# A change to a kernel

A Trainium2 kernel in raw Bass. Each change is traced through the code before it is run; then its result is given, and at the end why.

## The inputs

The reference program's inputs, by name, type and shape:

~~~text
L0_attn_data: float32 [4, 512, 512]
L0_attn_mask: int32 [512, 512]
L0_attn_weight: float32 [512, 512]
L0_attn_bias: float32 [512]
L0_ffn_c1_w: float32 [16, 512]
L0_ffn_c2_w: float32 [1792, 16]
L0_ffn_w1: float32 [1792, 512]
L0_ffn_w2t: float32 [1792, 512]
L1_attn_Wqkv: float32 [512, 384]
L1_attn_bqkv: float32 [384]
L1_attn_Wo: float32 [128, 512]
L1_attn_bo: float32 [512]
L1_ffn_base_w: float32 [512, 512]
L1_ffn_base_b: float32 [512]
L1_ffn_A: float32 [64, 512]
L1_ffn_B: float32 [16, 512, 64]
L1_ffn_router_w: float32 [16, 512]
~~~

## The kernel

This version passes the check below. Parts that the changes do not touch are left out, as marked.

~~~python
from contextlib import ExitStack
import concourse.bass as bass
import numpy as np
from concourse import mybir
P = 128
BANK = 512
ALU = mybir.AluOpType
ACT = mybir.ActivationFunctionType
AX = mybir.AxisListType
F32 = mybir.dt.float32
F32R = mybir.dt.float32r
BF16 = mybir.dt.bfloat16
# ... lines 13 to 32 left out
    out: bass.AP,
    experts: int,
):
# ... lines 36 to 42 stand in the diff
    SEG = 32
    KD = D // P
    TT = S // P
    CH = B
    PIECES = -(-INTER // BANK)
    PW = [min(BANK, INTER - p * BANK) for p in range(PIECES)]
    KE = E * R // P
# ... lines 50 to 55 left out
    x_rows = x_in.rearrange("b (t p) d -> b p t d", p=P)
# ... lines 57 to 64 left out
    with ctx:
        def sem(name):
            return ctx.enter_context(nc.semaphore(name))
# ... lines 68 to 70 left out
            def take(self, name, shape, dt=F32):
                t = nc.alloc_sbuf_tensor_at(name, shape, dt, offset=self.end)
                size = int(np.prod(shape[1:])) * mybir.dt.size(dt)
                self.end += -(-size // 32) * 32
                return t
        def raw_at(name, shape, offset):
            return nc.alloc_sbuf_tensor_at(name, shape, F32, offset=offset)
        def phase(at):
            return -(-at // BANK) * BANK
        few = Span(-(-nc.sbuf_base // 64) * 64)
        ident = few.take("ident", [P, P])
        ident_bf = few.take("ident_bf", [P, P], BF16)
        restart = few.take("restart", [P, BANK], BF16)
        restart_e = few.take("restart_e", [P, TT * E])
# ... lines 85 to 90 stand in the diff
        comb = few.take("comb", [P, TT, E])
        gate_p = few.take("gate_p", [P, TT, E])
        is_top = few.take("is_top", [P, TT, E])
        top_cnt = few.take("top_cnt", [P, TT, E])
        top_w = few.take("top_w", [P, 2, TT, E])
        row_a = few.take("row_a", [P, TT])
        top_p = few.take("top_p", [P, 2, TT])
        s_max = few.take("s_max", [P, TT])
        s_neg = few.take("s_neg", [P, TT])
        p_sum = few.take("p_sum", [P, TT])
        p_inv = few.take("p_inv", [P, TT])
        seg_top = few.take("seg_top", [P, BANK // SEG])
        both = Span(phase(few.end))
        x_tile = both.take("x_tile", [P, TT, D])
# ... lines 105 to 107 left out
        xT_hi = both.take("xT_hi", [P, KD, S], F32R)
        xT_lo = both.take("xT_lo", [P, KD, S], F32R)
# ... lines 110 to 112 left out
        c1_stack = span_c.take("c1_stack", [P, KD, P], F32R)
        c1_nat = span_c.take("c1_nat", [P, KD, RANK])
        span_s = Span(phase(span_c.end))
        ws_hi = span_s.take("ws_hi", [P, KD, D], F32R)
        ws_raw = raw_at("ws_raw", [P, KD, D], span_s.end)
        ws_lo = span_s.take("ws_lo", [P, KD, D], F32R)
# ... lines 119 to 126 left out
        w1_hi_t = span_1h.take("w1_hi_t", [P, IT, KD, P], F32R)
        span_1l = Span(span_1h.end)
        w1_raw = raw_at("w1_raw", [P, IT, KD, P], span_1l.end)
        w1_lo_t = span_1l.take("w1_lo_t", [P, IT, KD, P], F32R)
# ... lines 131 to 136 left out
        base_hi = next_1h.take("base_hi", [P, KD, D], F32R)
        base_raw = raw_at("base_raw", [P, KD, D], next_1l.end)
        base_lo = next_1l.take("base_lo", [P, KD, D], F32R)
# ... lines 140 to 142 left out
        prod_hi = next_1h.take("prod_hi", [P, KE, S], F32R)
        prod = raw_at("prod", [P, KE, S], next_1l.end)
        prod_lo = next_1l.take("prod_lo", [P, KE, S], F32R)
# ... lines 146 to 148 left out
        b_hi = next_2h.take("b_hi", [P, KE, D], F32R)
        b_raw = raw_at("b_raw", [P, KE, D], next_2l.end)
        b_lo = next_2l.take("b_lo", [P, KE, D], F32R)
        pT_hi = next_2h.take("pT_hi", [P, TT, S], F32R)
        pT_lo = next_2l.take("pT_lo", [P, TT, S], F32R)
# ... lines 154 to 170 left out
        probs = rest_t.take("probs", [P, TT, S])
# ... lines 172 to 175 left out
        v_lo = rest_t.take("v_lo", [P, TT, DH], F32R)
        assert max(phase(max(span_t.end, before_h.end)) + D * 4, rest_t.end) <= nc.sbuf_usable_end
        banks = [ctx.enter_context(nc.psum_tensor(f"bank{i}", [P, BANK], F32)) for i in range(8)]
# ... lines 179 to 185 stand in the diff
        ld_moments = sem("ld_moments")
        ld_res = sem("ld_res")
        st_rows = sem("st_rows")
        ld_c1 = sem("ld_c1")
# ... lines 190 to 192 left out
        ld_w1 = [sem(f"ld_w1_{i}") for i in range(IT)]
# ... lines 194 to 200 left out
        c1_zero = sem("c1_zero")
        c1_hi = sem("c1_hi")
        c1_split = sem("c1_split")
        c2_zero = sem("c2_zero")
        c2_hi = sem("c2_hi")
        c2_split = sem("c2_split")
        ws_hi_done = sem("ws_hi_done")
        ws_split = sem("ws_split")
        w1_hi = sem("w1_hi")
        w1_lo = sem("w1_lo")
        w2_hi = sem("w2_hi")
        w2_lo = sem("w2_lo")
        mask_sum = sem("mask_sum")
        mask_cnt = sem("mask_cnt")
        mask_on = sem("mask_on")
# ... lines 216 to 221 stand in the diff
        xn_ready = sem("xn_ready")
        xT_tr = sem("xT_tr")
        xT_hi_done = sem("xT_hi_done")
# ... lines 225 to 238 left out
        up_done = sem("up_done")
# ... lines 240 to 277 left out
        p_hi_done = sem("p_hi_done")
        p_split = sem("p_split")
# ... lines 280 to 286 left out
        y_read = sem("y_read")
        o_done = sem("o_done")
        o_read = sem("o_read")
        end_y_done = sem("end_y_done")
# ... lines 291 to 298 left out
        def transpose_rows(pe, g, tt):
            pe.wait_ge(xn_ready, g * TT + tt + 1)
# ... lines 301 to 304 left out
        def rows_hi(act, g, tt):
            act.wait_ge(xT_tr, (0 if opens(g) else g - CH + 1) * TT + tt + 1)
            nc.scalar.activation(xT_hi[:, :, tt * P:(tt + 1) * P],
                                 rows_bank(g, tt)[:].rearrange("p (k t) -> p k t", k=KD), ACT.Copy).then_inc(xT_hi_done, 1)
        def rows_lo(dve, g, tt):
            dve.wait_ge(xT_hi_done, g * TT + tt + 1)
            cols = slice(tt * P, (tt + 1) * P)
            nc.vector.tensor_tensor(xT_lo[:, :, cols], rows_bank(g, tt)[:].rearrange("p (k t) -> p k t", k=KD),
                                    xT_hi[:, :, cols].bitcast(F32), ALU.subtract).then_inc(xT_done, 1)
        def rows_stats(dve, g, tt):
            if tt == 0:
                dve.wait_ge(ld_x, g * 16 + 16)
            nc.vector.bn_stats(bn[:, tt, :], x_tile[:, tt, :]).then_inc(stats_in, 1)
        def rows_moments():
            for tt in range(TT):
# ... lines 320 to 341 stand in the diff
            act.wait_ge(xn_ready, g * KD + k + 1)
            nc.scalar.activation(xT_hi[:, k, :], x_tile[:, k, :], ACT.Copy).then_inc(xT_hi_done, 1)
        def turned_lo(dve, g, k):
            dve.wait_ge(xT_hi_done, g * KD + k + 1)
            nc.vector.tensor_tensor(xT_lo[:, k, :], x_tile[:, k, :], xT_hi[:, k, :].bitcast(F32), ALU.subtract).then_inc(xT_done, 1)
        def gate(gp, g, tt):
            gp.wait_ge(silu_done, g * TT + tt + 1)
            nc.gpsimd.tensor_tensor(g_tile[:, tt, :], g_tile[:, tt, :], s_tile[:, tt, :], ALU.mult).then_inc(s_free, 1)
            if tt == 0:
                gp.wait_ge(ld_res, g * 16 + 16)
            gp.wait_ge(s_free, g * TT + tt + 1 + TT)
            nc.gpsimd.tensor_tensor(g_tile[:, tt, :], g_tile[:, tt, :], x_res[:, tt, :], ALU.add).then_inc(rows_done, 1)
        def half(i):
            return slice(i * D // 2, (i + 1) * D // 2)
        def rows(tt):
            return slice(tt * P, (tt + 1) * P)
# ... lines 358 to 361 left out
        def three(dst, pairs, start=True, stop=True):
            mms = [(a, b) for ah, al, bh, bl in pairs for a, b in ((ah, bh), (ah, bl), (al, bh))]
            for n, (a, b) in enumerate(mms):
                last = nc.tensor.matmul(dst, a, b, start=(start and n == 0), stop=(stop and n == len(mms) - 1))
            return last
# ... lines 367 to 369 left out
        c2_f = first[:].bitcast(F32).rearrange("p a t n -> p (a t n)")[:, 0:INTER]
        C2_PARTS = [slice(0, BANK), slice(BANK, INTER)]
        up = [banks[0], banks[1]]
        acc = [banks[2 + tt] for tt in range(TT)]
        sel = banks[6]
        mask_bank = banks[5]
# ... lines 376 to 406 stand in the diff
                sp.dma_start(w2_raw[:, it - 2], w2[it - 2]).then_inc(ld_w2[it - 2], 16)
                if it == 4:
                    sp.dma_start(bias_a[:], b_s0.rearrange("(a n) -> a n", a=1).to_broadcast([P, D])).then_inc(ld_bias, 16)
            def turn(c, p, tt):
                sp.wait_ge(sel_count, c * NSEL + p * TT + tt + 1)
                sp.sem_inc(turns, 1)
                sp.dma_start_transpose(first[:, p % 2, 0:PW[p] // P, rows(tt)], counts[:, tt, 0:PW[p]])\
# ... lines 414 to 417 left out
            def next_b(i):
                part = slice(i * KE // 2, (i + 1) * KE // 2)
                sp.wait_ge(down_done, (CH - 1) * IT + part.stop)
                sp.dma_start(b_raw[:, part, :], lora_b[:, part, :]).then_inc(ld_b[i], 16)
            def next_rows(c, source):
                sp.wait_ge(xT_done, c * TT + TT)
                sp.dma_start(x_tile[:], source).then_inc(ld_x, 16)
                sp.dma_start(x_res[:], x_rows[c]).then_inc(ld_res, 16)
            def next_row(c, tt):
                if tt:
                    sp.wait_ge(stats_in, (c + 1) * TT + tt)
                else:
                    sp.wait_ge(xn_ready, c * TT + TT)
                sp.dma_start(row[:], x_rows[c + 1][:, tt, :]).then_inc(ld_row, 16)
            def moments_out(c):
                sp.wait_ge(rstd_step, c * 2 + 4)
                with nc.allow_non_contiguous_dma(reason="one column for each tile"):
                    sp.dma_start(moments_of[0], mean_var[:, :, 0]).then_inc(st_moments, 16)
                    sp.dma_start(moments_of[1], rstd[:]).then_inc(st_moments, 16)
            def moments_in(c):
                sp.wait_ge(st_moments, c * 32 + 32)
                sp.dma_start(bias_b[:], moments[0:1, :].to_broadcast([P, S])).then_inc(ld_moments, 16)
                sp.dma_start(row[:], moments[1:2, :].to_broadcast([P, S])).then_inc(ld_moments, 16)
            def chunk(c, source, last):
# ... lines 442 to 454 left out
                if last:
                    sp.wait_ge(s_biased, CH * TT)
                    sp.dma_start(bias_a[:], bo.rearrange("(a n) -> a n", a=1).to_broadcast([P, D])).then_inc(ld_bo, 16)
                    sp.wait_ge(xn_ready, CH * TT)
# ... lines 459 to 461 left out
                for tt in range(TT):
# ... lines 463 to 465 left out
                    if last and tt == 0:
                        sp.wait_ge(up_done, (CH - 1) * IT + KD + 1)
# ... lines 468 to 505 left out
            def rows_after(c, source):
                sp.wait_ge(xT_done, (c + CH) * TT + TT)
                sp.dma_start(x_tile[:], source).then_inc(ld_x, 16)
# ... lines 509 to 535 left out
            for i in range(2):
                sp.wait_ge(end_done, i + 1)
                sp.dma_start(out_rows[CH - 1][:, TT - 1, half(i)], g_tile[:, TT - 1, half(i)]).then_inc(st_out, 16)
            sp.wait_ge(st_out, CH * TT * 16 + 16)
        @block.gpsimd
        def _(gp):
            gp.memset(ident[:], 0.0).then_inc(consts_gp, 1)
            gp.memset(ident_bf[:], 0.0).then_inc(consts_gp, 1)
            gp.memset(neg_half[:], -0.5).then_inc(consts_gp, 1)
            gp.memset(eps[:], EPS).then_inc(consts_gp, 1)
            gp.wait_ge(consts_gp, 4)
            for m in (ident, ident_bf):
# ... lines 548 to 554 stand in the diff
            def w2_rest(it):
                gp.wait_ge(w2_hi, it + 1)
                nc.gpsimd.tensor_tensor(w2_lo_t[:, it, :], w2_raw[:, it, :], w2_hi_t[:, it, :].bitcast(F32),
                                        ALU.subtract).then_inc(w2_lo, 1)
            w1_rest(0)
            w1_rest(1)
            gp.wait_ge(c2_split, 2)
            for it in range(2, IT + 2):
                if it == 9:
                    rows_rstd(gp, 1)
# ... lines 565 to 567 left out
            gp.wait_ge(ld_bias, 16)
            nc.gpsimd.tensor_scalar(bias_a[:], bias_a[:], 0.5, 1.0, ALU.mult, ALU.mult).then_inc(half_bias, 1)
            gp.wait_ge(half_bias, 1)
            def head(c):
                for tt in range(TT):
                    gp.wait_ge(s0_read, c * TT + tt + 1)
                    nc.gpsimd.tensor_tensor(s_tile[:, tt, :], s_tile[:, tt, :], bias_a[:], ALU.add).then_inc(s_biased, 1)
            def next_layer():
                gp.wait_ge(wqkv_hi_done, 2)
                for k in range(KD):
                    nc.gpsimd.tensor_tensor(wqkv_lo[:, k, :], wqkv_raw[:, k, :], wqkv_hi[:, k, :].bitcast(F32),
                                            ALU.subtract).then_inc(wqkv_split, 1)
                nc.gpsimd.tensor_tensor(a_lo[:], a_raw[:], a_hi[:].bitcast(F32),
                                        ALU.subtract).then_inc(wqkv_split, 1)
                gp.wait_ge(ld_bo, 16)
                nc.gpsimd.tensor_scalar(bias_a[:], bias_a[:], 0.5, 1.0, ALU.mult, ALU.mult).then_inc(bo_half, 1)
                for k in range(KD):
                    gp.wait_ge(base_hi_done, k + 1)
                    nc.gpsimd.tensor_tensor(base_lo[:, k, :], base_raw[:, k, :], base_hi[:, k, :].bitcast(F32),
                                            ALU.subtract).then_inc(base_split, 1)
                gp.wait_ge(base_hi_done, KD + 1)
                nc.gpsimd.tensor_tensor(wo_lo[:], wo_raw[:], wo_hi[:].bitcast(F32),
                                        ALU.subtract).then_inc(base_split, 1)
            def next_b(ks):
                for k in ks:
                    gp.wait_ge(b_hi_done, k + 1)
# ... lines 594 to 629 left out
        def _(act):
# ... lines 631 to 662 left out
            def next_b(i):
                act.wait_ge(ld_b[i // 2], 16)
                for k in range(2 * i, 2 * i + 2):
                    nc.scalar.activation(b_hi[:, k, :], b_raw[:, k, :], ACT.Copy).then_inc(b_hi_done, 1)
            def body(c, first, last):
                for it in range(IT):
                    act.wait_ge(up_done, c * IT + it + 1)
                    if it:
                        act.wait_ge(h_split, c * IT + it)
                    nc.scalar.activation(h[:], up[it % 2][:], ACT.Relu).then_inc(relu_done, 1)
                    if first:
                        if it == 0:
                            for k in range(KD):
                                act.wait_ge(ws0_masked, k + 1)
                                nc.scalar.activation(ws_hi[:, k, :], ws_raw[:, k, :], ACT.Copy).then_inc(ws_hi_done, 1)
# ... lines 678 to 692 left out
                    nc.scalar.activation(h_hi[:, it % 2, :], h[:], ACT.Copy).then_inc(h_hi_done, 1)
                for tt in range(TT):
                    if last:
                        rows_hi(act, CH, tt)
                    else:
                        turned_hi(act, c + 1, tt)
                    if last and tt % 2:
                        next_b(2 + tt // 2)
                act.wait_ge(down_done, c * IT + IT)
# ... lines 702 to 714 stand in the diff
            t_round(0)
            w1_round(1)
            nc.scalar.activation(c2_stack[:, C2_PARTS[1]], c2_f[:, C2_PARTS[1]], ACT.Copy).then_inc(c2_hi, 1)
# ... lines 718 to 723 left out
            def probs_exp(c, tt):
                act.wait_ge(neg_max, c * TT + tt + 1)
                act.wait_ge(silu_done, (c + CH - 1) * TT + tt + 1)
                nc.scalar.activation(probs[:, tt, :], sc[tt % 2][:], ACT.Exp, bias=s_neg[:, tt:tt + 1], scale=QK_SCALE,
                                     accum_out=p_sum[:, tt:tt + 1]).then_inc(exp_done, 1)
            def prods_hi(c, kt):
                act.wait_ge(prod_done, c * KE + kt + 1)
# ... lines 731 to 737 stand in the diff
            def chunk(c, is_first, last):
                act.wait_ge(proj_done, c * 4 + 1)
                nc.scalar.activation(logits, pj[0][R:R + E, :], ACT.Copy).then_inc(logits_out, 1)
                for j in range(EPT):
                    last_read = nc.scalar.activation(res[j * R:(j + 1) * R, :], pj[0][0:R, :], ACT.Copy)
# ... lines 743 to 747 left out
                for j, src in enumerate((pj[1], sc[0], sc[1])):
                    if j == 2:
                        act.wait_ge(comb_tr, c + 1)
                        nc.scalar.activation(combT[0:E, :], tr[0][0:E, :], ACT.Copy).then_inc(comb_out, 1)
                    act.wait_ge(proj_done, c * 4 + j + 2)
                    nc.scalar.activation(qkv[:, j, :], src[:], ACT.Identity, bias=bqkv_col[:, j:j + 1]).then_inc(proj_read, 1)
                    if j < 2:
                        act.wait_ge(proj_read, c * 4 + j + 2)
                        nc.scalar.activation(qk_hi[:, j, :], qkv[:, j, :], ACT.Copy).then_inc(qk_hi_done, 1)
# ... lines 757 to 772 stand in the diff
                for tt in range(3):
                    gate_tanh(c, tt)
                if not last:
                    for tt in range(TT):
                        rows_hi(act, c + CH + 1, tt)
                    gate_tanh(c, 3)
                else:
                    for i in range(2):
                        act.wait_ge(end_g, i + 1)
                        nc.scalar.activation(probs[:, TT - 1, half(i)], g_tile[:, TT - 1, half(i)], ACT.Tanh,
                                             scale=0.5).then_inc(end_tanh, 1)
            chunk(0, True, False)
            with act.Fori(1, CH - 1) as c:
                chunk(c, False, False)
            chunk(CH - 1, False, True)
# ... lines 788 to 817 stand in the diff
            dve.wait_ge(consts_dve, 7)
            with nc.allow_low_precision(reason="counts of ones"):
                nc.vector.reduce_sum(row_cnt[:, 0:KD * MB].rearrange("p (k n) -> p k n", k=KD),
                                     mask_nat[:].rearrange("p k (n s) -> p k n s", s=SEG), AX.X).then_inc(mask_sum, 1)
            def c2_rest(i):
                dve.wait_ge(c2_hi, i + 1)
                part = c2_stack[2 * Q:3 * Q, C2_PARTS[i]]
                nc.vector.tensor_tensor(part, c2_f[2 * Q:3 * Q, C2_PARTS[i]], part.bitcast(F32),
                                        ALU.subtract).then_inc(c2_split, 1)
            def t_rest(c):
                dve.wait_ge(t_hi, c + 1)
                nc.vector.tensor_tensor(t_stack[Q:2 * Q, :], sel[Q:2 * Q, :], t_stack[Q:2 * Q, :].bitcast(F32),
                                        ALU.subtract).then_inc(t_split, 1)
# ... lines 831 to 843 left out
            def select_count(c, p, tt):
# ... lines 845 to 851 left out
                nc.vector.tensor_tensor_scan(kept[:, tt, 0:PW[p]], restart[:, 0:PW[p]], eq[:, 0:PW[p]], 0.0,
                                             ALU.mult, ALU.add).then_inc(sel_count, 1)
# ... lines 854 to 857 left out
            def body(c, last):
                for it in range(IT):
# ... lines 860 to 870 left out
                    nc.vector.scalar_tensor_tensor(h[:], which, 1.0, h[:], ALU.is_equal, ALU.mult).then_inc(h_masked, 1)
                    if last and IT - 8 <= it < IT - 4:
                        rows_stats(dve, c + 1, it - (IT - 8))
                    if last and it == IT - 4:
                        dve.wait_ge(stats_in, (c + 1) * TT + TT)
                    if not last and it in (1, 2, 3, 4):
# ... lines 877 to 882 stand in the diff
                    nc.vector.tensor_tensor(h_lo[:, it % 2, :], h[:], h_hi[:, it % 2, :].bitcast(F32),
                                            ALU.subtract).then_inc(h_split, 1)
                    if it == 0:
                        select_count(c, 1, 0)
                    if it == (IT - 4 if last else 5):
# ... lines 888 to 897 stand in the diff
                    else:
                        turned_lo(dve, c + 1, tt)
                for tt in range(TT):
                    dve.wait_ge(tanh_done, c * TT + tt + 1)
                    nc.vector.scalar_tensor_tensor(g_tile[:, tt, :], g_tile[:, tt, :], 1.0, acc[tt][:],
                                                   ALU.add, ALU.mult).then_inc(silu_done, 1)
            c2_rest(0)
            t_rest(0)
            dve.wait_ge(mask_cnt, 1)
# ... lines 907 to 920 stand in the diff
            for tt in range(1, TT):
                select(0, 0, tt)
# ... lines 923 to 931 left out
            def route(c):
# ... lines 933 to 961 left out
                step(v.tensor_tensor(top_w[:, 0], top_w[:, 0], top_w[:, 1], ALU.add))
                step(v.scalar_tensor_tensor(comb[:], top_w[:, 0], SCALING, wide(row_a), ALU.mult, ALU.mult))
                assert steps[0] == NROUTE
            def score_peak(c, tt):
# ... lines 966 to 968 left out
                nc.vector.tensor_scalar(s_neg[:, tt:tt + 1], s_max[:, tt:tt + 1], -QK_SCALE, None, ALU.mult).then_inc(neg_max, 1)
            def prods(c, kt):
                dve.wait_ge(ld_spread[kt // KG], c * EPT * 16 + EPT * 16)
# ... lines 972 to 978 stand in the diff
                if tt == 0:
                    dve.wait_ge(g_free, c + CH + 1)
                nc.vector.tensor_tensor(g_tile[:, tt, :], y[tt][:], bias_b[:], ALU.add).then_inc(y_read, 1)
            def s_out(c, tt):
# ... lines 983 to 986 left out
                nc.vector.scalar_tensor_tensor(s_tile[:, tt, :], sc[(tt + 1) % 2][:], p_inv[:, tt:tt + 1], bias_a[:],
                                               ALU.mult, ALU.add).then_inc(o_read, 1)
            def silu(c, tt):
                dve.wait_ge(tanh_done, (c + CH) * TT + tt + 1)
                nc.vector.scalar_tensor_tensor(g_tile[:, tt, :], probs[:, tt, :], 1.0, g_tile[:, tt, :],
                                               ALU.add, ALU.mult).then_inc(silu_done, 1)
            def end_tile(c):
# ... lines 994 to 997 left out
                for i in range(2):
                    g, s, t = g_tile[:, tt, half(i)], s_tile[:, tt, half(i)], probs[:, tt, half(i)]
                    dve.wait_ge(end_y_done, i + 1)
                    nc.vector.tensor_tensor(g, y_end[i][:, half(i)], bias_b[:, half(i)], ALU.add).then_inc(end_g, 1)
                    dve.wait_ge(end_g, i + 1)
                    nc.vector.tensor_tensor(s, s, g, ALU.mult).then_inc(end_gs, 1)
                    dve.wait_ge(end_gs, i + 1)
                    dve.wait_ge(end_tanh, i + 1)
                    nc.vector.scalar_tensor_tensor(g, t, 1.0, s, ALU.add, ALU.mult).then_inc(end_silu, 1)
                    dve.wait_ge(end_silu, i + 1)
                    nc.vector.tensor_tensor(g, g, x_res[:, tt, half(i)], ALU.add).then_inc(end_done, 1)
            def chunk(c, is_first, last):
# ... lines 1010 to 1012 left out
                for j in range(2):
                    dve.wait_ge(qk_hi_done, c * 2 + j + 1)
                    nc.vector.tensor_tensor(qk_lo[:, j, :], qkv[:, j, :], qk_hi[:, j, :].bitcast(F32),
                                            ALU.subtract).then_inc(qk_split, 1)
# ... lines 1017 to 1024 left out
                nc.vector.tensor_tensor(v_lo[:], tr[1][:].rearrange("p (t d) -> p t d", t=TT), v_hi[:].bitcast(F32),
                                        ALU.subtract).then_inc(v_split, 1)
                if not last:
                    dve.wait_ge(stats_in, (c + CH + 1) * TT + TT)
                score_peak(c, 1)
# ... lines 1030 to 1043 stand in the diff
                prods(c, 6)
                prods(c, 7)
                dve.wait_ge(exp_done, c * TT + TT)
                nc.vector.reciprocal(p_inv[:], p_sum[:]).then_inc(inv_step, 1)
                dve.wait_ge(inv_step, c * 2 + 1)
                nc.vector.tensor_scalar(p_inv[:], p_inv[:], 0.5, None, ALU.mult).then_inc(inv_step, 1)
                dve.wait_ge(a_hi_done, c + 1)
                nc.vector.tensor_tensor(at_lo[:], sc[0][:], at_hi[:].bitcast(F32), ALU.subtract).then_inc(a_split, 1)
# ... lines 1052 to 1070 left out
        def _(pe):
# ... lines 1072 to 1095 left out
            def up_product(c, it, early=False):
                if it >= 2:
                    pe.wait_ge(relu_done, c * IT + it - 1)
                elif not early:
                    pe.wait_ge(s0_read, c * TT + TT - 1 + it)
                pe.wait_ge(w1_lo, it + 1)
                three(up[it % 2][:], [(w1_hi_t[:, it, k, :], w1_lo_t[:, it, k, :], xT_hi[:, k, :], xT_lo[:, k, :])
                                      for k in range(KD)]).then_inc(up_done, 1)
# ... lines 1104 to 1153 left out
            def keep_going(n):
                for _ in range(n):
                    nc.tensor.matmul(banks[7][:], restart[:, 0:P], restart[:], start=True, stop=True)
            pe.wait_ge(restart_in, 2)
            keep_going(WARM[0])
            pe.wait_ge(consts_gp, 6)
            for tt in range(TT):
# ... lines 1161 to 1174 stand in the diff
            for tt in range(TT):
                s_product(0, tt, True)
                if tt < TT - 1:
# ... lines 1178 to 1190 left out
            def base(c, tt, k0=0, k1=KD):
                if k0 == 0:
                    pe.wait_ge(y_read, c * TT + tt + 1)
                    if tt < 2:
                        pe.wait_ge(proj_read, c * 4 + tt + 1)
                three(y[tt][:], [(xT_hi[:, k, rows(tt)], xT_lo[:, k, rows(tt)], base_hi[:, k, :], base_lo[:, k, :])
                                     for k in range(k0, k1)], start=(k0 == 0), stop=False)
            def lora(c, tt, k0, k1):
                for k in range(k0, k1):
                    if tt == 0:
                        pe.wait_ge(prod_split, c * KE + k + 1)
                    last = three(y[tt][:], [(prod_hi[:, k, rows(tt)], prod_lo[:, k, rows(tt)], b_hi[:, k, :], b_lo[:, k, :])],
# ... lines 1203 to 1226 stand in the diff
                    pe.wait_ge(o_read, c * TT + TT + tt - 1)
                three(sc[(tt + 1) % 2][:], [(at_hi[:, rows(tt)], at_lo[:, rows(tt)], wo_hi[:], wo_lo[:])]).then_inc(o_done, 1)
            def chunk(c, is_first, last_chunk):
# ... lines 1230 to 1233 left out
                three(pj[0][0:R + E, :], [(a_hi[:, k, :], a_lo[:, k, :], xT_hi[:, k, :], xT_lo[:, k, :])
                                          for k in range(KD)]).then_inc(proj_done, 1)
                for j, dst in enumerate((pj[1], sc[0], sc[1])):
                    if is_first and j == 1:
                        pe.wait_ge(silu_done, CH * TT)
                    if j == 1:
                        pe.wait_ge(o_read, c * TT + TT)
                    d = slice(j * DH, (j + 1) * DH)
# ... lines 1242 to 1249 stand in the diff
                        routed.then_inc(route_in, 1)
                        three(dst[:], parts[2:], start=False).then_inc(proj_done, 1)
                    elif j == 1:
                        three(dst[:], parts).then_inc(proj_done, 1)
                    else:
                        three(dst[:], parts[0:2], stop=False)
                        pe.wait_ge(route_step, c * NROUTE + NROUTE)
                        three(dst[:], parts[2:3], start=False, stop=False)
                        for tt in range(TT):
                            combined = nc.tensor.transpose(tr[0][0:E, rows(tt)], comb[:, tt, :], ident[:])
                        combined.then_inc(comb_tr, 1)
                        three(dst[:], parts[3:], start=False).then_inc(proj_done, 1)
# ... lines 1262 to 1265 left out
                base(c, 0, 0, 1)
                pe.wait_ge(proj_read, c * 4 + 4)
                for tt in range(TT):
                    last = nc.tensor.transpose(tr[1][:, rows(tt)], qkv[:, 2, rows(tt)], ident[:])
                last.then_inc(v_tr, 1)
                scores(c, 1)
                base(c, 0, 1, KD)
                scores(c, 2)
                base(c, 1, 0, 2)
# ... lines 1275 to 1294 stand in the diff
                lora(c, 1, 0, KE)
                project(c, 1)
                lora(c, 2, 0, KE)
                project(c, 2)
                if last_chunk:
# ... lines 1300 to 1302 left out
                else:
                    pe.wait_ge(y_read, c * TT + TT + 2)
# ... lines 1305 to 1316 left out
def kernel(**inputs):
    import concourse.bacc as bacc
    from concourse.bass_utils import run_bass_kernel_spmd
    x, w1, w2 = (np.asarray(inputs[n]) for n in ("L0_attn_data", "L0_ffn_w1", "L0_ffn_w2t"))
    D = x.shape[-1]
# ... lines 1322 to 1327 stand in the diff
    laid = {
        "x": x,
        "x_turned": x.transpose(0, 2, 1).reshape(x.shape[0], KD, P, -1).transpose(0, 2, 1, 3),
        "mask": by_k(np.asarray(inputs["L0_attn_mask"])),
# ... lines 1332 to 1338 stand in the diff
        "bqkv": np.asarray(inputs["L1_attn_bqkv"]),
        "wo": np.asarray(inputs["L1_attn_Wo"]),
        "bo": np.asarray(inputs["L1_attn_bo"]),
        "base_w": by_k(np.asarray(inputs["L1_ffn_base_w"])),
        "base_b": np.asarray(inputs["L1_ffn_base_b"]),
# ... lines 1344 to 1352 left out
    shape = arrays["in_x"].shape
# ... lines 1354 to 1357 left out
~~~

## The check

Each version is built for the chip and then run in the instruction-level simulator with its race detector on. The run must end, and the outputs must be finite and agree with the reference within bounds. A version can fail by a data race, a semaphore race, a deadlock, NaN or inf, wrong values, a read of memory that it has not written, or a refusal by the build. The simulator fills memory that was never written with NaN and refuses most reads of bytes that still belong to an earlier tile.

## Change 1, to the kernel above

~~~diff
--- before.py
+++ after.py
@@ -36,7 +36,7 @@
     B, S, D = x_in.shape
     IT = w1.shape[0]
     INTER = IT * P
-    RANK = c2_w.shape[0]
+    RANK = c1_w.shape[2]
     DH = wo.shape[0]
     E = experts
     R = a_w.shape[2] - E
@@ -85,6 +85,7 @@
         neg_half = few.take("neg_half", [P, TT])
         eps = few.take("eps", [P, TT])
         bn = few.take("bn", [P, TT, 6])
+        shift = few.take("shift", [P, TT])
         mean_var = few.take("mean_var", [P, TT, 2])
         rstd = few.take("rstd", [P, TT])
         bqkv_col = few.take("bqkv_col", [P, 3])
@@ -179,7 +180,7 @@
         consts_gp = sem("consts_gp")
         consts_dve = sem("consts_dve")
         restart_in = sem("restart_in")
-        ld_x_first = sem("ld_x_first")
+        ld_x_first = [sem(f"ld_x_first_{tt}") for tt in range(TT - 1)]
         ld_x = sem("ld_x")
         ld_row = sem("ld_row")
         st_moments = sem("st_moments")
@@ -216,6 +217,9 @@
         ws0_masked = sem("ws0_masked")
         half_bias = sem("half_bias")
         stats_in = sem("stats_in")
+        stats_first = sem("stats_first")
+        neg_mean = sem("neg_mean")
+        rstd_first = sem("rstd_first")
         stats = sem("stats")
         rstd_step = sem("rstd_step")
         shifted = sem("shifted")
@@ -320,22 +324,23 @@
                 last = nc.vector.bn_aggr(mean_var[:, tt, :], bn[:, tt, :])
             last.then_inc(stats, 1)
         def rows_rstd(gp, g):
-            gp.wait_ge(stats, g + 1)
+            gp.wait_ge(stats, g)
             nc.gpsimd.tensor_tensor(rstd[:], mean_var[:, :, 1], eps[:], ALU.add).then_inc(rstd_step, 1)
-            gp.wait_ge(rstd_step, g * 2 + 1)
+            gp.wait_ge(rstd_step, g * 2 - 1)
             nc.gpsimd.tensor_tensor(rstd[:], rstd[:], neg_half[:], ALU.pow).then_inc(rstd_step, 1)
         def rows_norm(dve, g, tts=range(TT)):
-            dve.wait_ge(rstd_step, g * 2 + 2)
+            dve.wait_ge(rstd_step, g * 2)
             for tt in tts:
                 nc.vector.tensor_scalar(x_tile[:, tt, :], x_tile[:, tt, :], mean_var[:, tt, 0:1],
                                         rstd[:, tt:tt + 1], ALU.subtract, ALU.mult).then_inc(xn_ready, 1)
         def turned_stats(dve, g, tt):
             dve.wait_ge(ld_row, ((g - 1) * TT + tt + 1) * 16)
             nc.vector.bn_stats(bn[:, tt, :], row[:]).then_inc(stats_in, 1)
-        def turned_norm(dve, g, k):
+        def turned_shift(dve, g, k):
             dve.wait_ge(ld_moments, g * 2 * 16)
             dve.wait_ge(ld_x, g * 16 + 16)
             nc.vector.tensor_tensor(x_tile[:, k, :], x_tile[:, k, :], bias_b[:], ALU.subtract).then_inc(shifted, 1)
+        def turned_scale(dve, g, k):
             dve.wait_ge(shifted, (g - 1) * KD + k + 1)
             nc.vector.tensor_tensor(x_tile[:, k, :], x_tile[:, k, :], row[:], ALU.mult).then_inc(xn_ready, 1)
         def turned_hi(act, g, k):
@@ -376,31 +381,29 @@
         first_bank = banks[7][:].bitcast(BF16)[:, 0:S]
         first_counts = [counts, first[:, 1]]
         NSEL = PIECES * TT
-        WARM = (28, 4)
+        WARM = (12, 2, 4)
         MB = D // SEG
         logits = qkv[R:R + E, 2, :]
         pj = [banks[0], banks[1]]
         y = [banks[tt] for tt in range(TT)]
-        y_end = [banks[3], banks[1]]
+        y_end = [banks[3], banks[6]]
         KG = KE // 4
         sc = [banks[4], banks[5]]
         tr = [banks[6], banks[7]]
+        pt = [banks[6], banks[7], banks[4], banks[5]]
         NROUTE = 18
         block = ctx.enter_context(nc.Block())
         @block.sync
         def _(sp):
-            for q in range(2):
-                sp.dma_start(x_tile[:, 2 * q:2 * q + 2, :], x_rows[0][:, 2 * q:2 * q + 2, :])\
-                    .then_inc(ld_x if q else ld_x_first, 16)
-                if q == 0:
-                    sp.dma_start(c1_nat[:], c1_w).then_inc(ld_c1, 16)
+            for tt in range(TT):
+                sp.dma_start(x_tile[:, tt, :], x_rows[0][:, tt, :]).then_inc(ld_x if tt == TT - 1 else ld_x_first[tt], 16)
+            for it in range(2):
+                sp.dma_start(w1_raw[:, it], w1[it]).then_inc(ld_w1[it], 16)
             sp.dma_start(mask_nat[:], mask).then_inc(ld_mask, 16)
-            sp.wait_ge(c2_zero, 1)
+            sp.wait_ge(c2_zero, 4)
             for q in range(4):
                 sp.dma_start(c2_f[q * Q:q * Q + RANK, :], c2_w).then_inc(ld_c2, 16)
-            sp.dma_start(w1_raw[:, 0], w1[0]).then_inc(ld_w1[0], 16)
             sp.dma_start(ws_raw[:], w_s0).then_inc(ld_ws0, 16)
-            sp.dma_start(w1_raw[:, 1], w1[1]).then_inc(ld_w1[1], 16)
             for it in range(2, IT + 2):
                 if it < IT:
                     sp.dma_start(w1_raw[:, it], w1[it]).then_inc(ld_w1[it], 16)
@@ -548,7 +551,14 @@
                 gp.affine_select(out=m[:], in_=m[:], compare_op=ALU.not_equal, fill=1.0, base=0,
                                  pattern=[[-1, P]], channel_multiplier=1).then_inc(consts_gp, 1)
             gp.sem_inc(s_free, TT)
-            rows_rstd(gp, 0)
+            for tt in range(TT):
+                one = slice(tt, tt + 1)
+                gp.wait_ge(neg_mean, tt + 1)
+                nc.gpsimd.tensor_tensor(rstd[:, one], mean_var[:, tt, 1:2], eps[:, one], ALU.add).then_inc(rstd_first, 1)
+                gp.wait_ge(rstd_first, 3 * tt + 1)
+                nc.gpsimd.tensor_tensor(rstd[:, one], rstd[:, one], neg_half[:, one], ALU.pow).then_inc(rstd_first, 1)
+                gp.wait_ge(rstd_first, 3 * tt + 2)
+                nc.gpsimd.tensor_tensor(shift[:, one], shift[:, one], rstd[:, one], ALU.mult).then_inc(rstd_first, 1)
             def w1_rest(it):
                 gp.wait_ge(w1_hi, it + 1)
                 nc.gpsimd.tensor_tensor(w1_lo_t[:, it], w1_raw[:, it], w1_hi_t[:, it].bitcast(F32), ALU.subtract).then_inc(w1_lo, 1)
@@ -702,13 +712,31 @@
                 act.wait_ge(g_free, c + 1)
                 for tt in range(TT):
                     nc.scalar.activation(g_tile[:, tt, :], acc[tt][:], ACT.Tanh, scale=0.5).then_inc(tanh_done, 1)
+            def first_norm(tt):
+                act.wait_ge(rstd_first, 3 * tt + 3)
+                nc.scalar.activation(x_tile[:, tt, :], x_tile[:, tt, :], ACT.Identity, bias=shift[:, tt:tt + 1],
+                                     scale=rstd[:, tt:tt + 1]).then_inc(xn_ready, 1)
+            nc.scalar.dma_start(c1_nat[:], c1_w).then_inc(ld_c1, 16)
+            act.wait_ge(consts_gp, 4)
+            nc.scalar.activation(s_neg[:], eps[:], ACT.Identity)
+            act.wait_ge(restart_in, 2)
+            quarter = INTER // 4
+            for q in range(4):
+                nc.scalar.activation(c2_f[:, q * quarter:(q + 1) * quarter], restart[:, 0:quarter], ACT.Copy,
+                                     scale=0.0).then_inc(c2_zero, 1)
             act.wait_ge(ld_c1, 16)
             act.wait_ge(c1_zero, 1)
             for q in range(4):
                 last_hi = nc.scalar.activation(c1_stack[:, :, q * Q:q * Q + RANK], c1_nat[:], ACT.Copy)
             last_hi.then_inc(c1_hi, 1)
-            for tt in range(TT):
-                rows_hi(act, 0, tt)
+            first_norm(0)
+            first_norm(1)
+            rows_hi(act, 0, 0)
+            first_norm(2)
+            rows_hi(act, 0, 1)
+            first_norm(3)
+            rows_hi(act, 0, 2)
+            rows_hi(act, 0, 3)
             w1_round(0)
             act.wait_ge(ld_c2, 4 * 16)
             nc.scalar.activation(c2_stack[:, C2_PARTS[0]], c2_f[:, C2_PARTS[0]], ACT.Copy).then_inc(c2_hi, 1)
@@ -731,7 +759,7 @@
                 nc.scalar.activation(prod_hi[:, kt, :], prod[:, kt, :], ACT.Copy).then_inc(prod_hi_done, 1)
             def probs_hi(c, kt):
                 act.wait_ge(p_tr, c * TT + kt + 1)
-                nc.scalar.activation(pT_hi[:, kt, :], tr[kt % 2][:], ACT.Copy).then_inc(p_hi_done, 1)
+                nc.scalar.activation(pT_hi[:, kt, :], pt[kt][:], ACT.Copy).then_inc(p_hi_done, 1)
             def gate_tanh(c, tt):
                 act.wait_ge(y_read, (c + 1) * TT + tt + 1)
                 nc.scalar.activation(probs[:, tt, :], g_tile[:, tt, :], ACT.Tanh, scale=0.5).then_inc(tanh_done, 1)
@@ -757,16 +785,19 @@
                 probs_exp(c, 0)
                 act.wait_ge(v_tr, c + 1)
                 nc.scalar.activation(v_hi[:], tr[1][:].rearrange("p (t d) -> p t d", t=TT), ACT.Copy).then_inc(v_hi_done, 1)
-                for tt in range(1, TT):
-                    probs_exp(c, tt)
-                for kt in range(3):
+                probs_exp(c, 1)
+                probs_exp(c, 2)
+                prods_hi(c, 0)
+                prods_hi(c, 1)
+                probs_exp(c, 3)
+                for kt in range(2, 4):
                     prods_hi(c, kt)
                 probs_hi(c, 0)
                 probs_hi(c, 1)
-                prods_hi(c, 3)
+                prods_hi(c, 4)
                 probs_hi(c, 2)
                 probs_hi(c, 3)
-                for kt in range(4, KE):
+                for kt in range(5, KE):
                     prods_hi(c, kt)
                 act.wait_ge(pv_done, c + 1)
                 nc.scalar.activation(at_hi[:], sc[0][:], ACT.Copy).then_inc(a_hi_done, 1)
@@ -788,30 +819,28 @@
         @block.vector
         def _(dve):
             nc.vector.memset(restart[:], 2.0).then_inc(restart_in, 1)
-            nc.vector.memset(restart_e[:], 2.0).then_inc(consts_dve, 1)
+            nc.vector.memset(c1_stack[:].bitcast(F32), 0.0).then_inc(c1_zero, 1)
             dve.wait_ge(restart_in, 1)
             nc.vector.memset(restart[:].rearrange("p (s n) -> p s n", n=SEG)[:, :, 0:1], 0.0).then_inc(restart_in, 1)
-            nc.vector.memset(c2_f, 0.0).then_inc(c2_zero, 1)
-            nc.vector.memset(c1_stack[:].bitcast(F32), 0.0).then_inc(c1_zero, 1)
+            nc.vector.memset(restart_e[:], 2.0).then_inc(consts_dve, 1)
             nc.vector.memset(seg_ones, 0.0).then_inc(consts_dve, 1)
-            dve.wait_ge(consts_dve, 2)
+            nc.vector.memset(comb[:], 0.0).then_inc(consts_dve, 1)
+            dve.wait_ge(consts_dve, 3)
             nc.vector.memset(restart_e[:].rearrange("p (s n) -> p s n", n=E)[:, :, 0:1], 0.0).then_inc(consts_dve, 1)
             for q in range(4):
                 nc.vector.memset(g_tile[q * Q:(q + 1) * Q, 0, q * Q:(q + 1) * Q], 1.0).then_inc(consts_dve, 1)
             dve.sem_inc(y_read, TT)
             dve.sem_inc(o_read, TT)
+            for tt in range(TT):
+                dve.wait_ge(ld_x if tt == TT - 1 else ld_x_first[tt], 16)
+                nc.vector.bn_stats(bn[:, tt, :], x_tile[:, tt, :]).then_inc(stats_in, 1)
+                dve.wait_ge(stats_in, tt + 1)
+                nc.vector.bn_aggr(mean_var[:, tt, :], bn[:, tt, :]).then_inc(stats_first, 1)
+                dve.wait_ge(stats_first, tt + 1)
+                nc.vector.tensor_scalar(shift[:, tt:tt + 1], mean_var[:, tt, 0:1], -1.0, None, ALU.mult).then_inc(neg_mean, 1)
             dve.wait_ge(c1_hi, 1)
             lo_rows = c1_stack[:, :, 3 * Q:3 * Q + RANK]
             nc.vector.tensor_tensor(lo_rows, c1_nat[:], lo_rows.bitcast(F32), ALU.subtract).then_inc(c1_split, 1)
-            dve.wait_ge(ld_x_first, 16)
-            for tt in range(2):
-                nc.vector.bn_stats(bn[:, tt, :], x_tile[:, tt, :]).then_inc(stats_in, 1)
-            dve.wait_ge(ld_x, 16)
-            for tt in range(2, TT):
-                nc.vector.bn_stats(bn[:, tt, :], x_tile[:, tt, :]).then_inc(stats_in, 1)
-            dve.wait_ge(stats_in, TT)
-            rows_moments()
-            rows_norm(dve, 0)
             for tt in range(TT):
                 rows_lo(dve, 0, tt)
             dve.wait_ge(ld_mask, 16)
@@ -877,6 +906,8 @@
                         turned_stats(dve, c + 1, it - 1)
                     if not last and it == 5:
                         dve.wait_ge(stats_in, (c + 1) * TT + TT)
+                    if not last and IT - 5 <= it < IT - 1:
+                        turned_shift(dve, c + 1, it - (IT - 5))
                     if it == 0:
                         select_largest(c, 1, 0)
                     dve.wait_ge(h_hi_done, c * IT + it + 1)
@@ -888,10 +919,8 @@
                         rows_moments()
                     if last and it == IT - 2:
                         rows_norm(dve, c + 1)
-                    if not last and IT - 4 <= it < IT - 1:
-                        turned_norm(dve, c + 1, it - (IT - 4))
-                    if not last and it == IT - 2:
-                        turned_norm(dve, c + 1, KD - 1)
+                    if not last and IT - 5 <= it < IT - 1:
+                        turned_scale(dve, c + 1, it - (IT - 5))
                 for tt in range(TT):
                     if last:
                         rows_lo(dve, c + 1, tt)
@@ -907,14 +936,17 @@
             nc.vector.tensor_scalar(on[:, 0:KD * MB], mask_bank[:, 0:KD * MB], 0.0, None, ALU.is_gt).then_inc(mask_on, 1)
             dve.wait_ge(mask_on, 1)
             dve.wait_ge(ld_ws0, 16)
+            def ws_rest(k):
+                dve.wait_ge(ws_hi_done, k + 1)
+                nc.vector.tensor_tensor(ws_lo[:, k, :], ws_raw[:, k, :], ws_hi[:, k, :].bitcast(F32),
+                                        ALU.subtract).then_inc(ws_split, 1)
             for k in range(KD):
                 part = ws_raw[:, k, :].rearrange("p (n s) -> p n s", s=SEG)
                 nc.vector.tensor_tensor(part, part, on[:, k * MB:(k + 1) * MB][:, :, None].to_broadcast([P, MB, SEG]),
                                         ALU.mult).then_inc(ws0_masked, 1)
-            for k in range(KD):
-                dve.wait_ge(ws_hi_done, k + 1)
-                nc.vector.tensor_tensor(ws_lo[:, k, :], ws_raw[:, k, :], ws_hi[:, k, :].bitcast(F32),
-                                        ALU.subtract).then_inc(ws_split, 1)
+                if k:
+                    ws_rest(k - 1)
+            ws_rest(KD - 1)
             select_largest(0, 0, 0)
             c2_rest(1)
             select_count(0, 0, 0)
@@ -972,7 +1004,7 @@
                 nc.vector.tensor_tensor(prod[:, kt, :], prod[:, kt, :], res[:], ALU.mult).then_inc(prod_done, 1)
             def probs_lo(c, kt):
                 dve.wait_ge(p_hi_done, c * TT + kt + 1)
-                nc.vector.tensor_tensor(pT_lo[:, kt, :], tr[kt % 2][:], pT_hi[:, kt, :].bitcast(F32),
+                nc.vector.tensor_tensor(pT_lo[:, kt, :], pt[kt][:], pT_hi[:, kt, :].bitcast(F32),
                                         ALU.subtract).then_inc(p_split, 1)
             def y_out(c, tt):
                 dve.wait_ge(y_done, c * TT + tt + 1)
@@ -1030,14 +1062,15 @@
                 if not last:
                     rows_moments()
                 score_peak(c, 2)
+                prods(c, 0)
+                prods(c, 1)
                 score_peak(c, 3)
                 if not last:
                     rows_norm(dve, c + CH + 1)
-                for kt in range(4):
+                for kt in range(2, 5):
                     prods(c, kt)
                 probs_lo(c, 0)
                 probs_lo(c, 1)
-                prods(c, 4)
                 prods(c, 5)
                 probs_lo(c, 2)
                 probs_lo(c, 3)
@@ -1161,14 +1194,17 @@
                 if tt == TT - 1:
                     pe.wait_ge(xT_done, 1)
                 transpose_rows(pe, 0, tt)
-            keep_going(WARM[1])
+                keep_going(WARM[1 if tt < TT - 1 else 2])
             pe.wait_ge(c1_split, 1)
             pe.wait_ge(xT_done, TT)
             rank_product()
+            pe.wait_ge(w1_lo, 1)
+            parts = [(w1_hi_t[:, 0, k, :], w1_lo_t[:, 0, k, :], xT_hi[:, k, :], xT_lo[:, k, :]) for k in range(KD)]
+            three(up[0][:], parts[0:2], stop=False)
             pe.wait_ge(mask_sum, 1)
             nc.tensor.matmul(mask_bank[:, 0:KD * MB], seg_ones, row_cnt[:, 0:KD * MB],
                              start=True, stop=True).then_inc(mask_cnt, 1)
-            up_product(0, 0, True)
+            three(up[0][:], parts[2:], start=False).then_inc(up_done, 1)
             pe.wait_ge(c2_split, 1)
             select(0, 0, 0)
             up_product(0, 1, True)
@@ -1203,24 +1239,27 @@
                                  start=False, stop=(k == KE - 1))
                 if k1 == KE:
                     last.then_inc(y_done, 1)
+            def end_base(c, i):
+                tt, cols = TT - 1, half(i)
+                if i == 0:
+                    pe.wait_ge(y_read, c * TT + TT)
+                else:
+                    pe.wait_ge(p_split, c * TT + TT)
+                three(y_end[i][:, cols], [(xT_hi[:, k, rows(tt)], xT_lo[:, k, rows(tt)], base_hi[:, k, cols], base_lo[:, k, cols])
+                                          for k in range(KD)], stop=False)
             def end_half(c, i):
                 tt, cols = TT - 1, half(i)
-                pe.wait_ge(y_read, c * TT + TT + 2 * i)
                 three(y_end[i][:, cols],
-                      [(xT_hi[:, k, rows(tt)], xT_lo[:, k, rows(tt)], base_hi[:, k, cols], base_lo[:, k, cols])
-                       for k in range(KD)]
-                      + [(prod_hi[:, k, rows(tt)], prod_lo[:, k, rows(tt)], b_hi[:, k, cols], b_lo[:, k, cols])
-                         for k in range(KE)]).then_inc(end_y_done, 1)
+                      [(prod_hi[:, k, rows(tt)], prod_lo[:, k, rows(tt)], b_hi[:, k, cols], b_lo[:, k, cols])
+                       for k in range(KE)], start=False).then_inc(end_y_done, 1)
             def probs_transpose(c, kt):
                 if kt == 0:
                     pe.wait_ge(comb_out, c + 1)
                     pe.wait_ge(exp_done, c * TT + TT)
                 elif kt == 1:
                     pe.wait_ge(v_split, c + 1)
-                else:
-                    pe.wait_ge(p_split, c * TT + kt - 1)
-                for tt in range(TT):
-                    last = nc.tensor.transpose(tr[kt % 2][:, rows(tt)], probs[:, tt, rows(kt)], ident[:])
+                for tt in range(TT):
+                    last = nc.tensor.transpose(pt[kt][:, rows(tt)], probs[:, tt, rows(kt)], ident[:])
                 last.then_inc(p_tr, 1)
             def project(c, tt):
                 if tt >= 2:
@@ -1242,8 +1281,11 @@
                     parts = [(wqkv_hi[:, k, d], wqkv_lo[:, k, d], xT_hi[:, k, :], xT_lo[:, k, :]) for k in range(KD)]
                     if j == 0:
                         three(dst[:], parts[0:1], stop=False)
+                        w_h, w_l, x_h, x_l = parts[1]
+                        nc.tensor.matmul(dst[:], w_h, x_h, start=False, stop=False)
+                        nc.tensor.matmul(dst[:], w_h, x_l, start=False, stop=False)
                         pe.wait_ge(logits_out, c + 1)
-                        three(dst[:], parts[1:2], start=False, stop=False)
+                        nc.tensor.matmul(dst[:], w_l, x_h, start=False, stop=False)
                         for tt in range(TT):
                             routed = nc.tensor.transpose(tr[0][:, tt * E:(tt + 1) * E], logits[:, rows(tt)],
                                                          ident[R:R + E, R:R + E])
@@ -1275,20 +1317,20 @@
                 scores(c, 3)
                 base(c, 1, 2, KD)
                 base(c, 2)
-                probs_transpose(c, 0)
-                probs_transpose(c, 1)
-                if not last_chunk:
-                    base(c, 3, 0, 2)
-                probs_transpose(c, 2)
-                probs_transpose(c, 3)
-                if not last_chunk:
-                    base(c, 3, 2, KD)
+                for kt in range(TT):
+                    probs_transpose(c, kt)
+                if last_chunk:
+                    end_base(c, 0)
+                else:
+                    base(c, 3)
                 if is_first:
                     pe.wait_ge(b_split, KE)
                 lora(c, 0, 0, 4)
                 pe.wait_ge(p_split, c * TT + TT)
                 three(sc[0][:], [(v_hi[:, k, :], v_lo[:, k, :], pT_hi[:, k, :], pT_lo[:, k, :])
                                  for k in range(TT)]).then_inc(pv_done, 1)
+                if last_chunk:
+                    end_base(c, 1)
                 lora(c, 0, 4, KE)
                 pe.wait_ge(a_split, c + 1)
                 project(c, 0)
@@ -1322,6 +1364,7 @@
     KD, IT = D // P, w1.shape[0] // P
     def by_k(w):
         return w.T.reshape(KD, P, -1).transpose(1, 0, 2)
+    c2 = np.asarray(inputs["L0_ffn_c2_w"])
     lora_b = np.asarray(inputs["L1_ffn_B"])
     E, _, R = lora_b.shape
     a_w = np.concatenate([np.asarray(inputs["L1_ffn_A"]), np.asarray(inputs["L1_ffn_router_w"])])
@@ -1332,7 +1375,7 @@
         "w_s0": by_k(np.asarray(inputs["L0_attn_weight"])),
         "b_s0": np.asarray(inputs["L0_attn_bias"]),
         "c1_w": by_k(np.asarray(inputs["L0_ffn_c1_w"])),
-        "c2_w": np.asarray(inputs["L0_ffn_c2_w"]).T,
+        "c2_w": c2.T,
         "w1": w1.reshape(IT, P, KD, P).transpose(0, 3, 2, 1),
         "w2": w2.reshape(IT, P, D),
         "wqkv": np.asarray(inputs["L1_attn_Wqkv"]).reshape(KD, P, -1).transpose(1, 0, 2),
~~~

### Trace

1. The hunks in order.
 - RANK is read from `c1_w.shape[2]`.
 - `shift` [P, TT] is added in SBUF.
 - `ld_x_first` becomes a list, and `stats_first`, `neg_mean`, `rstd_first` are added.
 - `rows_rstd` and `rows_norm` get thresholds lower by one group, and `turned_norm` is split into `turned_shift` and `turned_scale`.
 - WARM has three entries, `y_end[1]` is bank 6, and `pt` is banks 6, 7, 4, 5.
 - SP loads are reordered and wait on `c2_zero` 4.
 - GpSimd computes rstd and shift per tile on `rstd_first` in place of `rows_rstd(gp, 0)`.
 - ACT adds `first_norm`, the c1 load, a warm-up write of `s_neg`, and the zeroing of `c2_f`. `pt` replaces `tr` in `probs_hi`, and the layer-1 order changes.
 - DVE reorders its memsets, adds one of `comb`, does per-tile first statistics, moves the shift earlier, and interleaves `ws_rest`. `probs_lo` uses `pt`, and `prods` are reordered.
 - PE puts warm matmuls between the row transposes, splits the first up product, adds `end_base`, drops `p_split` waits in `probs_transpose`, and splits one `three` into single matmuls.
 - Host code names `c2`.

2. Is RANK the same? `by_k` gives [P, KD, rank], so `shape[2]` is the rank, and `c2.T` has it in dim 0. `shift` takes 4*TT bytes rounded to 32. Both hold.

3. Are the early tiles ordered? DVE for tt=0 waits `ld_x_first[0]` 16, then runs bn_stats (stats_in 1), bn_aggr (stats_first 1) and shift (neg_mean 1). GpSimd waits neg_mean 1, adds eps (rstd_first 1), pow (2), and shift*rstd (3). ACT waits `3 * tt + 3` = 3 and writes x_tile. At tt=3 the waits are ld_x 16, neg_mean 4, rstd_first 10, 11, then 12. The result is x*rstd - mean*rstd, which is right. x_tile has been read by bn_stats before neg_mean. The GpSimd reads of `eps` and `neg_half` follow its wait `consts_gp` 4.

4. Is `c2_f` written before its loads? Each of four ACT copies reads `restart[:, 0:quarter]` after restart_in 2, scaled by 0.0. SP waits c2_zero 4. The source is finite 2.0 or 0.0. The width fits BANK if INTER is at most 2048, and it is 1792. `s_neg` is written from `eps` after consts_gp 4 and long before DVE's `neg_max` writes, which follow through ACT's later signals.

5. What do the DVE constants count? There are restart_e, seg_ones and comb (3), the strided zero (4), and four g_tile blocks (8). The unchanged line is `dve.wait_ge(consts_dve, 7)`, whereas the old total was 7. Does the last block of `g_tile` escape? PE's use of `seg_ones` waits `mask_sum` 1, incremented by the later `reduce_sum` on DVE. The Trainium skill calls the VectorE queue strict FIFO, and several ops follow the memset before that sum, so the weaker threshold leaves no clear bad read. It remains a small risk.

6. Do the layer-1 banks collide? `pt[2]` and `pt[3]` are `sc[0]` and `sc[1]`. `probs_transpose` kt=0 waits `exp_done` c*TT+TT, so all score reads are over; kt=1 waits v_split for bank 7. The PV product into `sc[0]` waits p_split c*TT+TT, so ACT and DVE have both read bank 4. `y_end[1]`, bank 6, waits the same p_split. `y_end[0]`, bank 3, waits y_read c*TT+TT; with TT pre-added, that is all of chunk c-1 read. `end_base` opens with start, and `end_half` continues with start=False in an undisturbed bank. The accumulation holds.

7. Can the moved `prods` lock? ACT does exp 2, prods_hi 0 and 1, then exp 3; DVE does peak 2, prods 0 and 1, then peak 3. `prods` waits only on `ld_spread` in the printed line. The SP lines that issue it are left out, so nothing further can be settled there.

8. Who else counts `rstd_step`? Formerly `rows_rstd(gp, 0)` gave 2, and `rows_rstd(gp, 1)` brought it to 4. Now the first group uses `rstd_first`, so group 1 runs `gp.wait_ge(stats, g)` = 1, add (rstd_step 1), wait `g * 2 - 1` = 1, pow (rstd_step 2). Group g ends at 2g. `rows_norm` was lowered to `g * 2`. `stats` is consistent too: the first group increments `stats_first` only, and `rows_moments` for group 1 makes stats 1.

9. Is the SP wait lowered as well? The printed `moments_out(c)` has `sp.wait_ge(rstd_step, c * 2 + 4)`, and no hunk touches it. For the moments of group 1, c = 0: `moments_in(c)` waits st_moments `c * 32 + 32`, which is 32 for the first pair, and `turned_shift` wants ld_moments `g * 2 * 16` = 32 for g=1, so the first call is c=0. The old value 4 was exactly the end of group 1; the new count there is 2.

10. Can anything raise it from 2 to 4? That needs `rows_rstd(gp, 2)`, which waits stats 2. stats 2 comes from DVE's `rows_moments` in body(1). DVE in body(0), at it = IT-5, calls `turned_shift(dve, 1, 0)`, which waits ld_moments 32. Those loads are issued by SP in `moments_in(0)` after st_moments 32, whose stores sit behind the wait for rstd_step 4. So SP waits for GpSimd group 2, GpSimd for DVE body(1), and DVE body(0) for SP. The cycle closes with no timing dependence. For a middle c=1 the gap would be the same: 6 wanted, 4 given.

11. Could the per-tile code feed it? Its three instructions all increment `rstd_first`, so no.

12. Remaining places. `turned_scale` waits shifted (g-1)*KD+k+1, given by the `turned_shift` of the same trip. The split up product into bank 0 keeps start only on its first matmul, and `mask_bank` is bank 5. `w_h*x_h`, `w_h*x_l`, `w_l*x_h` match the order of `three`. `ws_rest(k-1)` waits ws_hi_done k, which ACT gives after ws0_masked k, already incremented.

13. Weighing: the cycle of step 10 is certain on every schedule once the turned path runs in body(0). The threshold 7 of step 5 is at most a possible fault and gives no clear bad read. The forecast is that the run stops in the first chunk of layer 0, with SP on rstd_step 4 and DVE on ld_moments 32.

Verdict before the run: it deadlocks (chance of passing: 4 in 100).

### Result

The version deadlocked.

~~~text
DeadlockException: Deadlock detected!
simulate(): machine quiescent with 10 timeline(s) still parked — deadlock:
  Core 0: ACT waits for DVE, DVE waits for SP, SP waits for PL, PL waits for ACT.
  The program has branches, so an instruction said to be still to come may never run.
  Core 0: ACT is stuck at I-1158 (Activation, kernel.py:682): h_split (Sem199) is 9 and must be >= 10. DVE I-2008 (TensorTensor, kernel.py:914) would add 1, but comes 2 instructions after I-2005, where DVE is stuck; 32 more instructions would add to it.
  Core 0: DVE is stuck at I-2005 (EventSemaphore, just before kernel.py:342): ld_moments (Sem109) is 0 and must be >= 32. SP I-194 (DMACopy, kernel.py:442) would add 16, but comes 2 instructions after I-191, where SP is stuck; 3 more instructions would add to it.
  Core 0: SP is stuck at I-191 (DMACopy, kernel.py:438): rstd_step (Sem173) is 2 and must be >= 4. PL I-744 (TensorTensor, kernel.py:328) would add 1, but comes 25 instructions after I-696, where PL is stuck; 5 more instructions would add to it.
  Core 0: PL is stuck at I-696 (TensorTensor, kernel.py:567): w2_hi (Sem161) is 12 and must be >= 13. ACT I-1160 (Activation, kernel.py:657) would add 1,
~~~

## Trying a fix

Step 9 found it: SP's `rstd_step` is 2 and must be >= 4 in `moments_out(0)`, leaving DVE's `ld_moments` at 0, not 32. The threshold must be `c * 2 + 2`. Step 5's `consts_dve` wait of 7 is also stale; the total is 8.

~~~diff
--- before.py
+++ after.py
@@ -434,5 +434,5 @@
                 sp.dma_start(row[:], x_rows[c + 1][:, tt, :]).then_inc(ld_row, 16)
             def moments_out(c):
-                sp.wait_ge(rstd_step, c * 2 + 4)
+                sp.wait_ge(rstd_step, c * 2 + 2)
                 with nc.allow_non_contiguous_dma(reason="one column for each tile"):
                     sp.dma_start(moments_of[0], mean_var[:, :, 0]).then_inc(st_moments, 16)
@@ -845,5 +845,5 @@
                 rows_lo(dve, 0, tt)
             dve.wait_ge(ld_mask, 16)
-            dve.wait_ge(consts_dve, 7)
+            dve.wait_ge(consts_dve, 8)
             with nc.allow_low_precision(reason="counts of ones"):
                 nc.vector.reduce_sum(row_cnt[:, 0:KD * MB].rearrange("p (k n) -> p k n", k=KD),
~~~

Group c + 1 now ends at `rstd_step` 2c + 2, so SP can store its moments and `turned_shift` gets its loads. All eight increments of `consts_dve` come before the raised wait, so it cannot lock. The remaining risk is a fault that the deadlock hid, in the reordered layer-1 products or bank uses, whose partners are partly left out; both printed counts agree. Chance of passing: 85 in 100.

The patched version passed the check.

The run confirms that the program ends with values within bounds and that no hidden fault of layer 1 shows in the check; the patched version was not run on a chip. The patch cures the deadlock and gives up no part of the change. The second hunk restores the full count, so DVE again waits for the last `g_tile` block, but its need is not proven. The check shows no other wait that needs mending.

## Why change 1 failed

The rule is arithmetic in the code: a wait on a semaphore must ask for a count that increments reachable without that wait can give. `sp.wait_ge(rstd_step, c * 2 + 4)` counted two increments of group 0 and two of each later group. Before the change, `rows_rstd(gp, 0)` gave the first two, so the threshold was met exactly. On a chip (not run) the semaphore waits are the same and the kernel would hang; the Trainium skill lists unsatisfiable semaphore waits as a usual cause of hangs.

The trace in hindsight. The forecast was right, and steps 8 to 10 decided it. Step 10 traced GpSimd to its later `stats` wait. In the run it is already parked at `w2_hi` behind ACT, an edge the trace did not name, though the dependency it gave also holds in the code. Step 5 counted eight increments against `dve.wait_ge(consts_dve, 7)`; the patched version waits for 8. Step 7 left the `ld_spread` issue order to left-out lines. The passing run settles that for the check.

To carry over. When a change moves one group's increments to a new semaphore, recompute every wait on the old one, on all engines, including waits in functions that no hunk touches. Here two helpers were lowered by 2 and the third waiter, on SP, was not.
